# A change to a kernel

A Trainium2 kernel in raw Bass. Each change is traced through the code before it is run; then its result is given, and at the end why.

## The inputs

From the reference program:

~~~python
kernel_name = 'mk_conv_seq_d4_conv_nhwc768_r2_ee526c'
~~~

The reference program's inputs, by name, type and shape:

~~~text
x: float32 [2, 64, 64, 384]
L0_conv_w1: float32 [2, 8, 48, 48]
L0_conv_b1: float32 [2, 8, 48]
L0_conv_w2: float32 [2, 8, 48, 48]
L0_conv_b2: float32 [2, 8, 48]
L1_conv_ln1_g: float32 [384]
L1_conv_ln1_b: float32 [384]
L1_conv_ln2_g: float32 [384]
L1_conv_ln2_b: float32 [384]
L1_conv_w1: float32 [2, 8, 48, 48]
L1_conv_b1: float32 [2, 8, 48]
L1_conv_w2: float32 [2, 8, 48, 48]
L1_conv_b2: float32 [2, 8, 48]
L1_conv_mlp_w1: float32 [384, 1536]
L1_conv_mlp_b1: float32 [1536]
L1_conv_mlp_w2: float32 [1536, 384]
L1_conv_mlp_b2: float32 [384]
L2_conv_w1r: float32 [48, 48]
L2_conv_w1i: float32 [48, 48]
L2_conv_b1: float32 [48, 2]
L2_conv_w2r: float32 [48, 48]
L2_conv_w2i: float32 [48, 48]
L2_conv_b2: float32 [48, 2]
L3_conv_w1: float32 [8, 48, 48, 2]
L3_conv_b1: float32 [8, 48, 2]
L3_conv_w2: float32 [8, 48, 48, 2]
L3_conv_b2: float32 [8, 48, 2]
~~~

## The kernel

This version passes the check below. Parts that the changes do not touch are left out, as marked.

~~~python
from contextlib import ExitStack
import concourse.bass as bass
from concourse import mybir
ALU = mybir.AluOpType
ACT = mybir.ActivationFunctionType
F32 = mybir.dt.float32
F32R = mybir.dt.float32r
P = 128
BATCH, SIDE, CHANNELS = 2, 64, 384
BLOCKS, BLOCK = 8, 48
PAIR = 2 * BLOCK
PAIRS = CHANNELS // PAIR
ROWPAIRS = SIDE * SIDE // P
CHUNK = 4
CHUNKS = ROWPAIRS // CHUNK
HALF = SIDE // 2
HIDDEN = 4 * CHANNELS
KC, HC = CHANNELS // P, HIDDEN // P
TOKENS = 4 * P
TILES = BATCH * SIDE * SIDE // TOKENS
LAG = 2
WPART = 2 * CHANNELS
# ... lines 23 to 25 left out
ONE_GELU = 8.0
LN_EPS = 1e-5
(C_D1, C_ID, C_D2, C_D2A, C_D2B, C_D5, C_D6) = [P * n for n in range(7)]
C_D5P, C_D5P0, C_SIGN = 7 * P, 9 * P, 11 * P
C_COLS = C_SIGN + 5
ROWS = PAIR + 1
SECOND, BIAS = ROWS, ROWS + PAIR
# ... lines 33 to 38 stand in the diff
POST_BESIDE = (((), (1, 2)), ((3,), (4,)), ((5,), (6,)), ((7,), (8, 9)))
F1_BESIDE = ((0,), (1,), (2, 3), (4, 5), (6, 7))
class Layer:
    def __init__(self, index, kh, forward, inverse, act, shrink, norm, chain_base):
        self.index, self.kh = index, kh
        self.forward, self.inverse = forward, inverse
        self.act, self.shrink, self.norm = act, shrink, norm
        if kh == SIDE:
            self.groups = [(0, 1, 1, [(0, SIDE, C_D2A, [0]), (SIDE, SIDE, C_D2B, [0])],
                            [(0, 0, C_D5, SIDE, 0, True, True), (1, 0, C_D5, SIDE, SIDE, True, True)])]
            for s in range(1, HALF, 4):
                n = min(4, HALF - s)
                self.groups.append((s, n, 2, [(0, SIDE, C_D2, [0, 2]), (SIDE, SIDE, C_D2, [1, min(3, n - 1)])],
                                    [(j % 2, j // 2, C_D5, P, j * P, True, True) for j in range(n)]))
        else:
            self.groups = []
            for s in range(0, HALF, 4):
                rows = [(j * HALF, HALF, C_D2A if s + j == 0 else C_D2, [j]) for j in range(4)]
                items = [(j, 0, C_D5P0 if s + j == 0 else C_D5P, 2 * P, 2 * j * P, True, True) for j in range(2)]
                self.groups.append((s, 4, 1, rows, items))
# ... lines 59 to 64 stand in the diff
        body(i, False)
    body(count - 1, True)
def first_of(i):
    return isinstance(i, int) and i == 0
def wait_past(engine, semaphore, value):
    if not isinstance(value, int) or value > 0:
        engine.wait_ge(semaphore, value)
def make_layers():
    layers, base = [], 0
    for index, (kh, fwd, inv, act, shrink, norm) in enumerate([
            (SIDE, 1.0, 1.0 / (SIDE * SIDE), ACT.Relu, True, False),
            (HALF, 1.0 / SIDE, 1.0 / SIDE, ACT.Gelu, False, True),
            (SIDE, 1.0 / SIDE, 1.0 / SIDE, ACT.Relu, True, False),
# ... lines 78 to 83 stand in the diff
    with ExitStack() as ctx:
        def sb(name, shape):
            return ctx.enter_context(nc.sbuf_tensor(name, shape, F32))
        def sbr(name, shape):
            return ctx.enter_context(nc.sbuf_tensor(name, shape, F32R))
        def sem(name):
            return ctx.enter_context(nc.semaphore(name))
        after = [nc.dram_tensor(f"after_{n}", (BATCH, SIDE * SIDE, CHANNELS), F32).ap() for n in range(4)]
        layer_in = [x, after[0], after[2], after[3]]
        layer_out = [after[0], after[1], after[3], out]
        UNIT = ROWPAIRS * PAIR
        const = sb("const", [P, C_COLS])
# ... lines 96 to 110 stand in the diff
        w2h, w2l = sbr("w2h", [P, KC * HIDDEN]), sbr("w2l", [P, KC * HIDDEN])
        with ExitStack() as scope:
            def sb(name, shape, dtype=F32):
                return scope.enter_context(nc.sbuf_tensor(name, shape, dtype))
            with nc.sbuf_tensor("wraw", [P, WPART], F32) as wraw, \
                    nc.sbuf_tensor("st", [P, BATCH * ROWPAIRS, PAIRS, 6], F32) as st:
                pass
            sb("early", [P, 2 * 4 * CHANNELS])
            xs1 = sb("xs1", [P, UNIT])
            res = sb("res", [P, 2, UNIT])
# ... lines 121 to 127 stand in the diff
            v = sb("v", [P, SIDE, 2, HALF])
# ... lines 129 to 134 stand in the diff
                return scope.enter_context(nc.sbuf_tensor(name, shape, dtype))
            xm = sb("xm", [P, 2, 4, CHANNELS])
            g = sb("g", [P, 2, TOKENS])
            gl = sb("gl", [P, 4, TOKENS], F32R)
            xh = sb("xh", [P, 2, 4, CHANNELS])
            om = sb("om", [P, 2, 4, CHANNELS])
# ... lines 141 to 146 stand in the diff
        F6_BANKS = (M2_BANK, F5_BANK)
        TURN_BANKS, MM1_BANKS, MM2_BANKS = (6, 7), (4, 5), (0, 1, 2, 3)
        s_const, s_wts = sem("s_const"), sem("s_wts")
        basis_high, basis_low = sem("basis_high"), sem("basis_low")
        x_loaded = [[sem(f"x_loaded{b}{part}") for part in range(HALVES)] for b in range(BATCH)]
        stored = [[sem(f"stored{b}{part}") for part in range(HALVES)] for b in range(BATCH)]
        w_loaded, w_ready = sem("w_loaded"), sem("w_ready")
# ... lines 154 to 159 stand in the diff
        gcol_ready, shifted = sem("gcol_ready"), sem("shifted")
        centred, gained, ln_step, sum_ready = sem("centred"), sem("gained"), sem("ln_step"), sem("sum_ready")
        st_done, mv_ready, rs_step, rstd_ready = sem("st_done"), sem("mv_ready"), sem("rs_step"), sem("rstd_ready")
        wpart_loaded, wpart_high, wpart_low = sem("wpart_loaded"), sem("wpart_high"), sem("wpart_low")
        m_loaded = [sem("m_loaded0"), sem("m_loaded1")]
        m_stored = [sem("m_stored0"), sem("m_stored1")]
        st2_done, mv2_ready, rs2_step, rstd2_ready = sem("st2_done"), sem("mv2_ready"), sem("rs2_step"), sem("rstd2_ready")
        xh_ready, skip_ready = sem("xh_ready"), sem("skip_ready")
        turned, mt_ready, mt_high, mt_low = sem("turned"), sem("mt_ready"), sem("mt_high"), sem("mt_low")
        mm1_done, g_ready, g_high, g_low = sem("mm1_done"), sem("g_ready"), sem("g_high"), sem("g_low")
        mm2_done, om_ready = sem("mm2_done"), sem("om_ready")
        def basis(col, width=P):
            return const[:, col:col + width]
# ... lines 173 to 180 left out
        def half_view(a, b, i, part):
            n = ROWPAIRS // HALVES
# ... lines 183 to 190 left out
        def _(sp):
            sp.dma_start(const[:, :], consts).then_inc(s_const, 16)
            def load_weights(L, i):
                sp.dma_start(wstage[0:ROWS, :, :],
                             spectral[L.index].rearrange("(g k) p n -> p g k n", k=2)[:, bass.ds(i, 1)]
                             .rearrange("p o k n -> p (o k) n")).then_inc(w_loaded, 16)
            def load_half(L, b, i, part):
                sp.dma_start(half_buffer(xs[b], part),
                             half_view(layer_in[L.index], b, i, part)).then_inc(x_loaded[b][part], 16)
            def spectral_layer(L, loaded, following):
                if not loaded:
                    for part in range(HALVES):
                        load_half(L, 0, 0, part)
                    load_weights(L, 0)
                    for part in range(HALVES):
                        load_half(L, 1, 0, part)
                if L.index == 0:
# ... lines 208 to 214 stand in the diff
                            for part in range(HALVES):
                                sp.wait_ge(stored[0][part], 16 * PAIRS * (L.index + 1))
                            for r in range(2):
                                sp.dma_start(xm[:, r], tile_view(after[1], r)).then_inc(m_loaded[r], 16)
                        for part in range(HALVES):
                            sp.wait_ge(res_ready, CHUNKS * (L.units + b) + HALF_CHUNKS * (part + 1) + i * (2 * CHUNKS))
                            sp.dma_start(half_view(layer_out[L.index], b, i, part),
# ... lines 222 to 224 left out
                            elif following:
                                sp.wait_ge(stored[b][part], 16 * (PAIRS * L.index + 1))
                                load_half(following, b, 0, part)
                iterate(sp, PAIRS, body)
            def split_loads():
                for n in range(2 * WPARTS):
                    if n:
                        sp.wait_ge(wpart_low, n)
                    m = n % WPARTS
                    if n < WPARTS:
                        src = w1[m // 2 * P:(m // 2 + 1) * P, m % 2 * WPART:(m % 2 + 1) * WPART]
                    else:
                        src = w2[2 * m * P:2 * (m + 1) * P, :].rearrange("(k p) n -> p k n", p=P)
                    dst = wraw[:, :] if n < WPARTS else wraw[:, :].rearrange("p (k n) -> p k n", k=2)
                    sp.dma_start(dst, src).then_inc(wpart_loaded, 16)
# ... lines 240 to 250 stand in the diff
                            for n in range(2):
                                sp.wait_ge(m_stored[n], 16 * TILES // (2 * BATCH))
                            for part in range(HALVES):
                                load_half(layers[2], 0, 0, part)
                            load_weights(layers[2], 0)
                        sp.wait_ge(om_ready, 4 * (r + 1) + i * 8)
                        sp.dma_start(tile_view(after[2], 2 * i + r), om[:, r]).then_inc(m_stored[r], 16)
                        if not last:
                            sp.dma_start(xm[:, r], tile_view(after[1], 2 * i + (2 + r))).then_inc(m_loaded[r], 16)
                iterate(sp, TILES // 2, body)
                for r in range(2):
                    sp.wait_ge(m_stored[r], 16 * TILES // 2)
                for part in range(HALVES):
                    load_half(layers[2], 1, 0, part)
            spectral_layer(layers[0], False, layers[1])
            spectral_layer(layers[1], True, None)
            token_mlp_moves()
            spectral_layer(layers[2], True, layers[3])
            spectral_layer(layers[3], True, None)
            for b in range(BATCH):
                for part in range(HALVES):
                    sp.wait_ge(stored[b][part], 16 * PAIRS * 4)
        @block.tensor
        def _(pe):
            pe.wait_ge(s_const, 16)
            pe.wait_ge(basis_low, 1)
            def f1(L, b, i, k):
                if L.norm:
                    pe.wait_ge(centred, CHUNKS * b + k + 1 + i * (2 * CHUNKS))
                    src = res[:, b]
                else:
                    if k % HALF_CHUNKS == 0:
                        pe.wait_ge(x_loaded[b][k // HALF_CHUNKS], 16 * (PAIRS * L.index + 1) + i * 16)
                    src = xs[b]
                if k >= 2:
                    pe.wait_ge(y_ready, CHUNKS * (L.units + b) + k - 1 + i * (2 * CHUNKS))
                for j in range(CHUNK):
                    r = CHUNK * k + j
                    mm = pe.matmul(ps[0:PAIR, F1_BANKS[k % 2], j * P:(j + 1) * P],
                                   src[:, r * PAIR:(r + 1) * PAIR], basis(C_D1), start=True, stop=True)
                mm.then_inc(f1_done, 1)
            def post(L, b, i, t, beside):
# ... lines 293 to 298 left out
                if k >= 0:
# ... lines 300 to 302 left out
                    for m, (d, data) in enumerate([(d6h, vth), (d6h, vtl), (d6l, vth)]):
                        mm = pe.matmul(ps[:, F6_BANKS[k % 2], 0:CHUNK * PAIR], d[:, :], data[:, k % 2, :],
                                       start=m == 0, stop=m == 2)
                    mm.then_inc(f6_done, 1)
                if t < CHUNKS:
                    for j in range(CHUNK):
                        r = 2 * (CHUNK * t + j)
                        mm = pe.transpose(ps[:, TT_BANKS[t % 2], j * PAIR:(j + 1) * PAIR],
                                          v[0:PAIR, r:r + 2].rearrange("p a b c -> p (a b c)"),
                                          ident[0:PAIR, 0:PAIR])
                    mm.then_inc(tt_done, 1)
            def turn(r, i, k):
# ... lines 315 to 318 left out
                for j in range(4):
                    mm = pe.transpose(ps[:, TURN_BANKS[k % 2], j * P:(j + 1) * P],
                                      xh[:, r, j, k * P:(k + 1) * P], ident)
                mm.then_inc(turned, 1)
            def chain(L, b, i, before, after):
                done = L.chain + b * L.n
                step = 2 * L.n
# ... lines 326 to 328 left out
                for t in range(L.n + STAGES - 1):
                    k = t - 5
                    if 0 <= k < L.n:
                        pe.wait_ge(u_ready, done + k + 1 + i * step)
                        if k == 0 and before:
                            pe.wait_ge(res_ready, before_done + before[2] * (2 * CHUNKS))
                        if k >= 1:
                            pe.wait_ge(v_ready, done + k + i * step)
                        for half, pos, col, width, to, first, final in L.groups[k][4]:
                            mm = pe.matmul(ps[0:PAIR, F5_BANK, to:to + width],
                                           u[:, k % 2, half, pos * PAIR:(pos + 1) * PAIR],
                                           basis(col, width), start=first, stop=final)
                        mm.then_inc(f5_done, 1)
                    k = t - 4
                    if 0 <= k < L.n:
                        pe.wait_ge(h_ready, 2 * (done + k + 1) + i * (2 * step))
                        if k == 0 and before:
                            pe.wait_ge(res_ready, before_done - 1 + before[2] * (2 * CHUNKS))
                        npos = L.groups[k][2]
                        to = ps[:, M2_BANK, 0:npos * 2 * PAIR].rearrange("p (a q n c) -> p a q n c", a=2, q=npos, n=2)
                        for pos in range(npos):
                            for n in range(2):
                                mm = pe.matmul(to[:, :, pos, n], h[0:ROWS, k % 2, n, pos * P:(pos + 1) * P],
                                               w[0:ROWS, n, SECOND:BIAS].rearrange("p (a c) -> p a c", a=2),
                                               start=True, stop=True)
# ... lines 354 to 366 stand in the diff
                        pe.wait_ge(zs_ready, done + k + 1 + i * step)
                        for pos in range(L.groups[k][2]):
                            for n in range(2):
                                at, to = (2 * pos + n) * PAIR, (2 * n + pos) * P
                                mm = pe.transpose(ps[0:PAIR, T2_BANK, to:to + P], zs[:, k % 2, at:at + PAIR], ident)
                        mm.then_inc(t2_done, 1)
                    k = t - 1
                    if 0 <= k < L.n:
                        pe.wait_ge(z_ready, done + k + 1 + i * step)
                        npos = L.groups[k][2]
                        to = ps[:, F2_BANK, 0:npos * 2 * PAIR].rearrange("p (q n a c) -> p q n a c", q=npos, n=2, a=2)
                        src = z[:, k % 2, :].rearrange("p (s n c) -> p s n c", n=2, c=BLOCK)
                        for ri in range(2):
                            for p0, rows, col, slots in L.groups[k][3]:
                                stop = slots[-1] + 1
                                by = slots[1] - slots[0] if len(slots) > 1 else 1
                                mm = pe.matmul(to[p0:p0 + rows, :, :, ri], basis(col + ri * SIDE, rows),
                                               src[:, slots[0]:stop:by], start=True, stop=True)
                        mm.then_inc(f2_done, 1)
# ... lines 386 to 389 left out
                    if k < L.n:
# ... lines 391 to 395 left out
                        s0, slots = L.groups[k][0:2]
                        for j in range(slots):
                            mm = pe.transpose(ps[:, T_BANK, j * PAIR:(j + 1) * PAIR],
                                              y[0:PAIR, s0 + j].rearrange("p a b -> p (a b)"),
                                              ident[0:PAIR, 0:PAIR])
                        mm.then_inc(t_done, 1)
# ... lines 402 to 409 left out
            def spectral_layer(L, previous, following):
                if not previous:
                    for k in range(CHUNKS):
                        f1(L, 0, 0, k)
                    if L.index > 0:
                        pe.wait_ge(om_ready, 4 * TILES)
                def body(i, last):
                    before = (previous, 1, PAIRS - 1) if first_of(i) else (L, 1, i - 1)
# ... lines 418 to 420 left out
                iterate(pe, PAIRS, body)
                if not following:
                    for t in range(POST_STEPS):
                        post(L, 1, PAIRS - 1, t, False)
            def token_mlp():
                def first(r, i, n):
# ... lines 427 to 430 left out
                    for k in range(KC):
                        at = slice(k * HIDDEN + n * P, k * HIDDEN + (n + 1) * P)
                        for m, (a, b) in enumerate([(w1h, mth), (w1h, mtl), (w1l, mth)]):
                            mm = pe.matmul(ps[:, MM1_BANKS[n % 2], :], a[:, at], b[:, r, k, :],
                                           start=k == 0 and m == 0, stop=k == KC - 1 and m == 2)
                    mm.then_inc(mm1_done, 1)
                def second(r, i, n):
# ... lines 438 to 440 left out
                    at = slice(n * CHANNELS, (n + 1) * CHANNELS)
                    for j in range(4):
                        part = slice(j * P, (j + 1) * P)
                        for m, (a, b) in enumerate([(gh, w2h), (gh, w2l), (gl, w2h)]):
                            mm = pe.matmul(ps[:, MM2_BANKS[j], 0:CHANNELS], a[:, n % 4, part], b[:, at],
                                           start=n == 0 and m == 0, stop=n == HC - 1 and m == 2)
                        if n == HC - 1:
                            mm.then_inc(mm2_done, 1)
# ... lines 449 to 459 left out
                pe.wait_ge(res_ready, CHUNKS * layers[2].units)
                iterate(pe, TILES // 2, body)
            spectral_layer(layers[0], None, layers[1])
            spectral_layer(layers[1], layers[0], None)
            token_mlp()
            spectral_layer(layers[2], None, layers[3])
            spectral_layer(layers[3], layers[2], None)
        @block.scalar
        def _(act):
            def f1(L, b, i, k):
                act.wait_ge(f1_done, CHUNKS * (L.units + b) + k + 1 + i * (2 * CHUNKS))
                r = 2 * CHUNK * k
                to = y[0:PAIR].rearrange("p k a r -> p r a k")[:, r:r + 2 * CHUNK]
                src = ps[0:PAIR, F1_BANKS[k % 2], :].rearrange("p (r a k) -> p r a k", a=2, k=HALF)
                if not L.norm:
                    act.activation(to, src, ACT.Copy).then_inc(y_ready, 1)
# ... lines 476 to 478 left out
                act.activation(to, src, ACT.Identity, scale=gcol[0:PAIR, 0:1]).then_inc(y_ready, 1)
# ... lines 480 to 483 left out
            def post(L, b, i, t):
                if t < CHUNKS:
                    act.wait_ge(tt_done, CHUNKS * (L.units + b) + t + 1 + i * (2 * CHUNKS))
                    act.activation(vth[:, t % 2, :], ps[:, TT_BANKS[t % 2], 0:CHUNK * PAIR],
                                   ACT.Copy).then_inc(vt_high, 1)
            def turn(r, i, k):
                act.wait_ge(turned, KC * r + k + 1 + i * (2 * KC))
                act.activation(mt[:, k, :], ps[:, TURN_BANKS[k % 2], :], ACT.Identity,
                               scale=colp[:, HC + k:HC + k + 1],
                               bias=colp[:, HC + KC + k:HC + KC + k + 1]).then_inc(mt_ready, 1)
            def chain(L, b, i, before, after):
                done = L.chain + b * L.n
                step = 2 * L.n
                if before:
                    post(*before, 0)
                for t in range(L.n + STAGES - 1):
                    k = t - 5
                    if 0 <= k < L.n:
                        act.wait_ge(f5_done, done + k + 1 + i * step)
                        s0, slots = L.groups[k][0:2]
                        act.activation(v[0:PAIR].rearrange("p r a k -> p k a r")[:, s0:s0 + slots],
                                       ps[0:PAIR, F5_BANK, 0:slots * P].rearrange("p (k a r) -> p k a r", a=2, r=SIDE),
                                       ACT.Copy, scale=L.inverse).then_inc(v_ready, 1)
                    k = t - 3
                    if 0 <= k < L.n:
                        act.wait_ge(m1_done, done + k + 1 + i * step)
                        width = L.groups[k][2] * P
                        for n in range(2):
                            act.activation(h[0:ROWS, k % 2, n, 0:width],
                                           ps[0:ROWS, M1_BANK, n * 2 * P:n * 2 * P + width],
                                           L.act, bias=w[0:ROWS, n, BIAS:W_COLS]).then_inc(h_ready, 1)
                    k = t - 2
# ... lines 516 to 522 stand in the diff
                        for p in POST_BESIDE[t][0]:
                            post(*before, p)
                    k = t
                    if k < L.n:
                        act.wait_ge(t_done, done + k + 1 + i * step)
                        n = L.groups[k][1] * PAIR
                        act.activation(z[:, k % 2, 0:n], ps[:, T_BANK, 0:n], ACT.Copy).then_inc(z_ready, 1)
                    if before and t < len(POST_BESIDE):
                        for p in POST_BESIDE[t][1]:
                            post(*before, p)
                    if after and t >= L.n:
                        for p in F1_BESIDE[t - L.n]:
# ... lines 535 to 541 stand in the diff
                        act.activation(wpart(w1h, w2h, t - SPLIT_AT), wraw[:, :], ACT.Copy).then_inc(wpart_high, 1)
            def spectral_layer(L, previous, following):
                if not previous:
                    for k in range(CHUNKS):
                        f1(L, 0, 0, k)
                def body(i, last):
                    before = (previous, 1, PAIRS - 1) if first_of(i) else (L, 1, i - 1)
                    after = (L, 0, i + 1) if not last else (following, 0, 0)
                    chain(L, 0, i, before if before[0] else None, (L, 1, i))
                    chain(L, 1, i, (L, 0, i), after if after[0] else None)
                iterate(act, PAIRS, body)
                if not following:
                    for t in range(POST_STEPS):
                        post(L, 1, PAIRS - 1, t)
            def token_mlp():
                def first(r, i, n):
                    act.wait_ge(mm1_done, HC * r + n + 1 + i * (2 * HC))
                    wait_past(act, g_low, HC * r + n - 1 + i * (2 * HC))
                    act.activation(g[:, n % 2, :], ps[:, MM1_BANKS[n % 2], :], ACT.Gelu,
# ... lines 561 to 571 left out
                act.wait_ge(res_ready, CHUNKS * layers[2].units)
                iterate(act, TILES // 2, body)
            spectral_layer(layers[0], None, layers[1])
            spectral_layer(layers[1], layers[0], None)
            token_mlp()
            spectral_layer(layers[2], None, layers[3])
            spectral_layer(layers[3], layers[2], None)
        @block.vector
        def _(dve):
            dve.wait_ge(s_const, 16)
            dve.tensor_copy(d6h[:, :], basis(C_D6)).then_inc(basis_high, 1)
            dve.wait_ge(basis_high, 1)
            dve.tensor_tensor(d6l[:, :], basis(C_D6), d6h[:, :], ALU.subtract).then_inc(basis_low, 1)
            def chain(L, b, i, before, extra):
# ... lines 586 to 592 stand in the diff
                    k = t - 4
                    if 0 <= k < L.n:
                        dve.wait_ge(m2_done, done + k + 1 + i * step)
                        n = L.groups[k][2] * PAIR
                        if L.shrink:
                            dve.tensor_scalar(clamp[:, 0:2 * n], ps[:, M2_BANK, 0:2 * n], LAMBDA, -LAMBDA,
                                              ALU.min, ALU.max).then_inc(clamped, 1)
                            dve.wait_ge(clamped, shrunk + k + 1 + i * step)
                        for half in range(2):
                            rows = slice(half * SIDE, (half + 1) * SIDE)
                            for ri in range(2):
                                at = slice(ri * n, (ri + 1) * n)
                                to = u[ri * SIDE:(ri + 1) * SIDE, k % 2, half, 0:n]
                                if L.shrink:
                                    ins = dve.tensor_tensor(to, ps[rows, M2_BANK, at], clamp[rows, at], ALU.subtract)
# ... lines 608 to 613 stand in the diff
                        n = L.groups[k][2] * 2 * PAIR
                        dve.tensor_scalar(zs[:, k % 2, 0:n], ps[:, F2_BANK, 0:n],
                                          L.forward, None, ALU.mult).then_inc(zs_ready, 1)
                    if before and t < len(POST_BESIDE):
                        for p in POST_BESIDE[t][0] + POST_BESIDE[t][1]:
                            post(*before, p)
                    if before and before[0].index == 0:
# ... lines 621 to 625 left out
            def split(n):
                dve.wait_ge(wpart_high, n + 1)
                dve.tensor_tensor(wpart(w1l, w2l, n), wraw[:, :], wpart(w1h, w2h, n),
                                  ALU.subtract).then_inc(wpart_low, 1)
            def aggregate(b, part):
                n = ROWPAIRS // HALVES
                dve.wait_ge(st_done, (2 * PAIRS - 1 + b) * ROWPAIRS)
                for r in range(b * ROWPAIRS + part * n, b * ROWPAIRS + (part + 1) * n):
                    dve.bn_aggr(mv[:, r, :], st[:, r].rearrange("p a b -> p (a b)")).then_inc(mv_ready, 1)
            def centre(b, i, k):
                if k % HALF_CHUNKS == 0:
                    part = k // HALF_CHUNKS
                    dve.wait_ge(x_loaded[b][part], 16 * (PAIRS + 1) + i * 16)
                    dve.wait_ge(stored[b][part], 16 * PAIRS + i * 16)
                if k == 0:
                    if first_of(i):
                        dve.wait_ge(mv_ready, (b + 1) * ROWPAIRS)
                        dve.wait_ge(rstd_ready, b + 1)
                for r in range(k * CHUNK, (k + 1) * CHUNK):
                    at, row = slice(r * PAIR, (r + 1) * PAIR), b * ROWPAIRS + r
                    ins = dve.tensor_scalar(res[:, b, at], xs[b][:, at], mv[:, row, 0:1], rstd[:, row:row + 1],
                                            ALU.subtract, ALU.mult)
                ins.then_inc(centred, 1)
            def post(L, b, i, t):
                base = CHUNKS * (L.units + b)
                k = t - POST_SKEW
                if k == 0:
                    if L.norm:
                        dve.wait_ge(sum_ready, b + 1 + i * 2)
                    else:
                        for part in range(HALVES):
                            dve.wait_ge(x_loaded[b][part], 16 * (PAIRS * L.index + 1) + i * 16)
                    if not L.norm and not (L.index == 0 and first_of(i)):
                        for part in range(HALVES):
                            dve.wait_ge(stored[b][part], 16 * PAIRS * L.index + i * 16)
                if k >= 0:
                    dve.wait_ge(f6_done, base + k + 1 + i * (2 * CHUNKS))
                    at = slice(k * CHUNK * PAIR, (k + 1) * CHUNK * PAIR)
                    dve.tensor_tensor(res[:, b, at], ps[:, F6_BANKS[k % 2], 0:CHUNK * PAIR], xs[b][:, at],
                                      ALU.add).then_inc(res_ready, 1)
                if t < CHUNKS:
                    dve.wait_ge(vt_high, base + t + 1 + i * (2 * CHUNKS))
                    dve.tensor_tensor(vtl[:, t % 2, :], ps[:, TT_BANKS[t % 2], 0:CHUNK * PAIR], vth[:, t % 2, :],
                                      ALU.subtract).then_inc(vt_low, 1)
            def unit_statistics(b, i, k):
                dve.wait_ge(res_ready, CHUNKS * b + k + 1 + i * (2 * CHUNKS))
                for r in range(k * CHUNK, (k + 1) * CHUNK):
                    dve.bn_stats(st[:, b * ROWPAIRS + r, i if isinstance(i, int) else bass.ds(i, 1), :],
                                 res[:, b, r * PAIR:(r + 1) * PAIR]).then_inc(st_done, 1)
# ... lines 675 to 685 stand in the diff
                for j in range(4):
                    dve.tensor_scalar(xh[:, r, j, :], xm[:, r, j, :], mv2[:, r, j, 0:1], rstd2[:, r, j:j + 1],
                                      ALU.subtract, ALU.mult).then_inc(xh_ready, 1)
            def split_input(r, i, k):
                dve.wait_ge(mt_ready, KC * r + k + 1 + i * (2 * KC))
                dve.tensor_copy(mth[:, r, k, :], mt[:, k, :]).then_inc(mt_high, 1)
                dve.wait_ge(mt_high, KC * r + k + 1 + i * (2 * KC))
                dve.tensor_tensor(mtl[:, r, k, :], mt[:, k, :], mth[:, r, k, :],
                                  ALU.subtract).then_inc(mt_low, 1)
            def spectral_layer(L, previous, following):
# ... lines 696 to 698 left out
                def body(i, last):
                    first, second = {}, {}
                    if L.index == 0 and first_of(i):
                        first = {SPLIT_AT + t: [lambda t=t: split(t)] for t in range(2 * WPARTS)}
# ... lines 703 to 710 left out
                    if L.index == 0 and last:
                        second = centre_steps(0, 0)
                        second.update({4 + part: [lambda part=part: aggregate(0, part)] for part in range(HALVES)})
                    before = (previous, 1, PAIRS - 1) if first_of(i) else (L, 1, i - 1)
                    chain(L, 0, i, before if before[0] else None, first)
                    chain(L, 1, i, (L, 0, i), second)
                iterate(dve, PAIRS, body)
                if not following:
                    for t in range(POST_STEPS):
                        post(L, 1, PAIRS - 1, t)
                        if L.norm and t < KC:
                            split_input(0, 0, t)
            def token_mlp():
                def split_hidden(r, i, n):
                    dve.wait_ge(g_high, HC * r + n + 1 + i * (2 * HC))
                    dve.tensor_tensor(gl[:, n % 4, :], g[:, n % 2, :], gh[:, n % 4, :],
                                      ALU.subtract).then_inc(g_low, 1)
                def results(r, i):
                    if r == 0 and first_of(i):
                        for part in range(HALVES):
                            dve.wait_ge(stored[1][part], 16 * PAIRS * 2)
                    dve.wait_ge(skip_ready, r + 1 + i * 2)
                    wait_past(dve, m_stored[r], i * 16)
                    for j in range(4):
                        dve.wait_ge(mm2_done, 4 * r + j + 1 + i * 8)
                        dve.tensor_tensor(om[:, r, j, :], ps[:, MM2_BANKS[j], 0:CHANNELS], xm[:, r, j, :],
                                          ALU.add).then_inc(om_ready, 1)
# ... lines 738 to 752 left out
            spectral_layer(layers[0], None, layers[1])
            spectral_layer(layers[1], layers[0], None)
            token_mlp()
            spectral_layer(layers[2], None, layers[3])
            spectral_layer(layers[3], layers[2], None)
        @block.gpsimd
        def _(pool):
            pool.memset(power[:, :], -0.5).then_inc(rs_step, 1)
            pool.memset(eps[:, :], LN_EPS).then_inc(rs_step, 1)
            pool.wait_ge(s_const, 16)
            def weights(L, i):
                pool.wait_ge(w_loaded, 16 * (PAIRS * L.index + 1) + i * 16)
                wait_past(pool, m2_done, L.chain + i * (2 * L.n))
                real = C_SIGN + (1 if L.act == ACT.Gelu else 0)
                imag = SECOND + BLOCK
                src, to = wstage[0:ROWS], w[0:ROWS]
                pool.tensor_tensor(to[:, :, 0:BLOCK], src[:, :, 0:BLOCK],
                                   const[0:ROWS, C_SIGN:C_SIGN + 1].unsqueeze(1).to_broadcast([ROWS, 2, BLOCK]),
                                   ALU.mult).then_inc(w_ready, 1)
                pool.tensor_copy(to[:, :, BLOCK:ROWS], src[:, :, BLOCK:ROWS]).then_inc(w_ready, 1)
                pool.tensor_scalar(to[:, :, SECOND:imag], src[:, :, SECOND:imag], const[0:ROWS, real:real + 1], None,
                                   ALU.mult).then_inc(w_ready, 1)
                if L.act == ACT.Gelu:
                    pool.tensor_scalar(to[:, :, imag:BIAS], src[:, :, imag:BIAS],
                                       const[0:ROWS, C_SIGN + 2:C_SIGN + 3], None, ALU.mult).then_inc(w_ready, 1)
# ... lines 778 to 783 stand in the diff
                pool.tensor_tensor(gcol[0:PAIR, :], lncol[0:PAIR, bass.ds(i, 1), :].rearrange("p o a -> p (o a)"),
                                   const[0:PAIR, C_SIGN + 3:C_SIGN + 5], ALU.mult).then_inc(gcol_ready, 1)
            def gain(b, i):
                rv = res[:, b, :].rearrange("p (r c) -> p r c", c=PAIR)
                gain = lnrow[:, 0:1, bass.ds(i * PAIR, PAIR)].to_broadcast([P, ROWPAIRS, PAIR])
                pool.wait_ge(f1_done, CHUNKS * (layers[1].units + b + 1) + i * (2 * CHUNKS))
                pool.tensor_tensor(rv, rv, gain, ALU.mult).then_inc(gained, 1)
            def residual(b, i):
                xv = xs[b][:, :].rearrange("p (r c) -> p r c", c=PAIR)
                rv = res[:, b, :].rearrange("p (r c) -> p r c", c=PAIR)
                shift = lnrow[:, 1:2, bass.ds(i * PAIR, PAIR)].to_broadcast([P, ROWPAIRS, PAIR])
                pool.wait_ge(gained, b + 1 + i * 2)
                pool.tensor_tensor(xv, xv, rv, ALU.add).then_inc(ln_step, 1)
                pool.wait_ge(ln_step, b + 1 + i * 2)
                pool.tensor_tensor(xv, xv, shift, ALU.add).then_inc(sum_ready, 1)
            def spectral_layer(L, previous, following):
                def body(i, last):
                    if L.norm:
                        gain(1, i)
                        residual(1, i)
                    if not last:
                        if L.norm:
                            norm_columns(i + 1)
                        weights(L, i + 1)
                        if L.norm:
                            gain(0, i + 1)
# ... lines 810 to 816 stand in the diff
                        if following.norm:
                            gain(0, 0)
                            root(1)
                            residual(0, 0)
                if not previous:
                    weights(L, 0)
                iterate(pool, PAIRS, body)
# ... lines 824 to 838 stand in the diff
                with pool.Fori(0, TILES // 2) as i:
                    root2(0, i)
                    root2(1, i)
            spectral_layer(layers[0], None, layers[1])
            spectral_layer(layers[1], layers[0], None)
            token_mlp()
            spectral_layer(layers[2], None, layers[3])
            spectral_layer(layers[3], layers[2], None)
def host_constants():
    import numpy as np
    n, f = np.arange(SIDE), 2 * np.pi / SIDE
# ... lines 850 to 852 left out
    d1 = np.kron(np.eye(2), col.reshape(SIDE, SIDE))
    inv = 2 * col.transpose(1, 2, 0)
    inv[:, 0] /= 2
    d6 = np.kron(np.eye(2), inv.reshape(SIDE, SIDE))
    c, s = np.cos(f * np.outer(n, n)), np.sin(f * np.outer(n, n))
    o = np.zeros((SIDE, SIDE))
# ... lines 859 to 862 left out
    def pair(first):
        m = np.zeros((2, 2, HALF, 2, 2 * SIDE))
        for slot, d in enumerate((first, d5)):
            m[:, slot, :, slot, :] = d.reshape(2, SIDE, 2 * SIDE)[:, :HALF]
        return m.reshape(P, 4 * SIDE)
    sign = np.ones((P, 5))
    sign[BLOCK:PAIR, 0:2] = -1
    sign[ONE_ROW, 1:3] = 1 / ONE_GELU
    sign[:, 4] = SIDE
    return np.concatenate([d1, np.eye(P), d2, d2a, d2b, d5, d6, pair(d5), pair(d5a), sign],
                          1).astype(np.float32)
def pack_spectral(w1, b1, w2, b2, one):
    import numpy as np
    t = np.zeros((BLOCKS, ROWS, W_COLS), np.float32)
    for row in range(2):
        rows = slice(row * BLOCK, (row + 1) * BLOCK)
        for to in range(2):
            t[:, rows, to * BLOCK:(to + 1) * BLOCK] = w1[row ^ to]
            t[:, rows, SECOND + to * BLOCK:SECOND + (to + 1) * BLOCK] = w2[row ^ to]
        t[:, ONE_ROW, SECOND + row * BLOCK:SECOND + (row + 1) * BLOCK] = b2[row]
# ... lines 883 to 885 left out
def kernel(**inputs):
# ... lines 887 to 901 left out
    arrays = {
        "x": a["x"].reshape(BATCH, SIDE * SIDE, CHANNELS),
# ... lines 904 to 906 left out
        "lncol": np.stack([a["L1_conv_ln1_g"], a["L1_conv_ln1_b"]], 1).reshape(PAIRS, PAIR, 2).transpose(1, 0, 2),
# ... lines 908 to 911 left out
        "b2": a["L1_conv_mlp_b2"],
# ... lines 913 to 916 left out
    out = nc.dram_tensor("out", (BATCH, SIDE * SIDE, CHANNELS), F32, kind="ExternalOutput").ap()
    build(nc, *args, out)
    r = run_bass_kernel_spmd(nc, [arrays], core_ids=[0])
    return np.asarray(r.results[0]["out"]).reshape(BATCH, SIDE, SIDE, CHANNELS)
~~~

## The check

Each version is built for the chip and then run in the instruction-level simulator with its race detector on. The run must end, and the outputs must be finite and agree with the reference within bounds. A version can fail by a data race, a semaphore race, a deadlock, NaN or inf, wrong values, a read of memory that it has not written, or a refusal by the build. The simulator fills memory that was never written with NaN and refuses most reads of bytes that still belong to an earlier tile.

## Change 1, to the kernel above

~~~diff
--- before.py
+++ after.py
@@ -33,6 +33,7 @@
 W_COLS = BIAS + 1
 HALVES = 2
 HALF_CHUNKS = CHUNKS // HALVES
+W_STEPS = 8
 STAGES = 6
 POST_SKEW = 2
 POST_STEPS = CHUNKS + POST_SKEW
@@ -59,6 +60,8 @@
         self.units = index * 2 * PAIRS
         self.chain = chain_base
         self.n = len(self.groups)
+        self.split = kh == SIDE
+        self.skip = 0
 def iterate(engine, count, body):
     body(0, False)
     with engine.Fori(1, count - 1) as i:
@@ -78,6 +81,8 @@
             (SIDE, 1.0 / SIDE, 1.0 / SIDE, ACT.Relu, True, False)]):
         layers.append(Layer(index, kh, fwd, inv, act, shrink, norm, base))
         base += 2 * PAIRS * layers[-1].n
+        if index > 1:
+            layers[-1].skip = 2 * PAIRS * layers[1].n
     return layers
 def build(nc, x, consts, spectral, ln1, lncol_in, cols, w1, w2, b2, out):
     layers = make_layers()
@@ -96,15 +101,14 @@
         lnrow = sb("lnrow", [P, 2, CHANNELS])
         lncol = sb("lncol", [P, PAIRS, 2])
         gcol = sb("gcol", [P, 2])
-        b2row = sb("b2row", [P, CHANNELS])
         colp = sb("colp", [P, HC + 2 * KC])
-        stat = sb("stat", [P, 2, 4, 6])
+        stat = sb("stat", [P, 4, 6])
         mv = sb("mv", [P, BATCH * ROWPAIRS, 2])
         rstd = sb("rstd", [P, BATCH * ROWPAIRS])
         mv2 = sb("mv2", [P, 2, 4, 2])
         rstd2 = sb("rstd2", [P, 2, 4])
-        power = sb("power", [P, BATCH * ROWPAIRS])
-        eps = sb("eps", [P, BATCH * ROWPAIRS])
+        power = sb("power", [P, 1])
+        eps = sb("eps", [P, 1])
         counts = sb("counts", [P, 4])
         d6h, d6l = sbr("d6h", [P, P]), sbr("d6l", [P, P])
         w1h, w1l = sbr("w1h", [P, KC * HIDDEN]), sbr("w1l", [P, KC * HIDDEN])
@@ -121,7 +125,9 @@
             y = sb("y", [P, HALF, 2, SIDE])
             z = sb("z", [P, 2, 4 * PAIR])
             zs = sb("zs", [P, 2, 4 * PAIR])
-            zf = sb("zf", [P, 2, 2, 2 * P])
+            with nc.sbuf_tensor("zf", [P, 2, 2, 2 * P], F32) as zf:
+                pass
+            zfh, zfl = sb("zfh", [P, 2, 2, 2 * P], F32R), sb("zfl", [P, 2, 2, 2 * P], F32R)
             h = sb("h", [P, 2, 2, 2 * P])
             clamp = sb("clamp", [P, 4 * PAIR])
             u = sb("u", [P, 2, 2, 2 * PAIR])
@@ -129,6 +135,7 @@
             vth, vtl = sb("vth", [P, 2, CHUNK * PAIR], F32R), sb("vtl", [P, 2, CHUNK * PAIR], F32R)
             wstage = sb("wstage", [P, 2, W_COLS])
             w = sb("w", [P, 2, W_COLS])
+            wh, wl = sb("wh", [P, 2, ROWS], F32R), sb("wl", [P, 2, ROWS], F32R)
             xs = (sb("xs0", [P, UNIT]), xs1)
         with ExitStack() as scope:
             def sb(name, shape, dtype=F32):
@@ -141,6 +148,7 @@
             mt = sb("mt", [P, KC, TOKENS])
             mth, mtl = sb("mth", [P, 2, KC, TOKENS], F32R), sb("mtl", [P, 2, KC, TOKENS], F32R)
             gh = sb("gh", [P, 4, TOKENS], F32R)
+            b2row = sb("b2row", [P, CHANNELS])
         ps = ctx.enter_context(nc.psum_tensor("ps", [P, 8, 512], F32))
         T_BANK, F2_BANK, T2_BANK, M1_BANK, M2_BANK, F5_BANK = range(6)
         F1_BANKS = TT_BANKS = (6, 7)
@@ -154,6 +162,7 @@
         f1_done, t_done, f2_done, m1_done = sem("f1_done"), sem("t_done"), sem("f2_done"), sem("m1_done")
         m2_done, f5_done, tt_done, f6_done = sem("m2_done"), sem("f5_done"), sem("tt_done"), sem("f6_done")
         y_ready, z_ready, zf_ready, h_ready = sem("y_ready"), sem("z_ready"), sem("zf_ready"), sem("h_ready")
+        zf_low = sem("zf_low")
         clamped, u_ready, v_ready = sem("clamped"), sem("u_ready"), sem("v_ready")
         vt_high, vt_low, res_ready = sem("vt_high"), sem("vt_low"), sem("res_ready")
         t2_done, zs_ready = sem("t2_done"), sem("zs_ready")
@@ -208,7 +217,7 @@
                     split_loads()
                 def body(i, last):
                     if not last or following:
-                        sp.wait_ge(w_ready, 5 * (PAIRS * L.index + 1) + i * 5)
+                        sp.wait_ge(w_ready, W_STEPS * (PAIRS * L.index + 1) + i * W_STEPS)
                         load_weights(following if last else L, 0 if last else i + 1)
                     for b in range(BATCH):
                         if L.index == 1 and last and b == 1:
@@ -240,11 +249,11 @@
                 sp.dma_start(lnrow[:, :, :], ln1.rearrange("a c -> (a c)").partition_broadcast(P)
                              .rearrange("p (a c) -> p a c", a=2)).then_inc(s_wts, 16)
                 sp.dma_start(lncol[0:PAIR, :, :], lncol_in).then_inc(s_wts, 16)
-                sp.dma_start(b2row[:, :], b2.partition_broadcast(P)).then_inc(s_wts, 16)
                 sp.dma_start(colp[:, :], cols).then_inc(s_wts, 16)
             def token_mlp_moves():
                 for part in range(HALVES):
                     sp.wait_ge(stored[1][part], 16 * PAIRS * 2)
+                sp.dma_start(b2row[:, :], b2.partition_broadcast(P)).then_inc(s_wts, 16)
                 def body(i, last):
                     for r in range(2):
                         if last and r == 1:
@@ -354,13 +363,19 @@
                         mm.then_inc(m2_done, 1)
                     k = t - 3
                     if 0 <= k < L.n:
-                        pe.wait_ge(zf_ready, done + k + 1 + i * step)
+                        if L.split:
+                            pe.wait_ge(zf_low, done - L.skip + k + 1 + i * step)
+                        else:
+                            pe.wait_ge(zf_ready, done + k + 1 + i * step)
                         if k == 0 and b == 0:
-                            pe.wait_ge(w_ready, 5 * (PAIRS * L.index + 1) + i * 5)
+                            pe.wait_ge(w_ready, W_STEPS * (PAIRS * L.index + 1) + i * W_STEPS)
                         width = L.groups[k][2] * P
                         for n in range(2):
-                            mm = pe.matmul(ps[0:ROWS, M1_BANK, n * 2 * P:n * 2 * P + width], w[0:PAIR, n, 0:ROWS],
-                                           zf[0:PAIR, k % 2, n, 0:width], start=True, stop=True)
+                            to = ps[0:ROWS, M1_BANK, n * 2 * P:n * 2 * P + width]
+                            parts = [(wh, zfh), (wh, zfl), (wl, zfh)] if L.split else [(w, zf)]
+                            for m, (weight, data) in enumerate(parts):
+                                mm = pe.matmul(to, weight[0:PAIR, n, 0:ROWS], data[0:PAIR, k % 2, n, 0:width],
+                                               start=m == 0, stop=m == len(parts) - 1)
                         mm.then_inc(m1_done, 1)
                     k = t - 2
                     if 0 <= k < L.n:
@@ -516,7 +531,7 @@
                     if 0 <= k < L.n:
                         act.wait_ge(t2_done, done + k + 1 + i * step)
                         width = L.groups[k][2] * P
-                        act.activation(zf[0:PAIR, k % 2, :, 0:width],
+                        act.activation((zfh if L.split else zf)[0:PAIR, k % 2, :, 0:width],
                                        ps[0:PAIR, T2_BANK, :].rearrange("p (n m) -> p n m", n=2)[:, :, 0:width],
                                        ACT.Copy).then_inc(zf_ready, 1)
                     if before and t < len(POST_BESIDE):
@@ -535,7 +550,7 @@
                             f1(*after, p)
                     if L.norm and not after and 0 <= t - L.n - 1 < KC:
                         if t == L.n + 1:
-                            act.wait_ge(s_wts, 64)
+                            act.wait_ge(s_wts, 48)
                         turn(0, 0, t - L.n - 1)
                     if L.index == 0 and b == 0 and first_of(i) and 0 <= t - SPLIT_AT < 2 * WPARTS:
                         act.wait_ge(wpart_loaded, 16 * (t - SPLIT_AT + 1))
@@ -586,7 +601,7 @@
                 done = L.chain + b * L.n
                 step = 2 * L.n
                 urgent = L.norm or isinstance(i, int) and i == PAIRS - 1
-                shrunk = done if L.index == 0 else done - 2 * PAIRS * layers[1].n
+                shrunk = done - L.skip
                 if before:
                     post(*before, 0)
                 for t in range(L.n + STAGES - 1):
@@ -608,6 +623,13 @@
                                 else:
                                     ins = dve.tensor_copy(to, ps[rows, M2_BANK, at])
                         ins.then_inc(u_ready, 1)
+                    k = t - 2
+                    if 0 <= k < L.n and L.split:
+                        dve.wait_ge(zf_ready, done + k + 1 + i * step)
+                        width = L.groups[k][2] * P
+                        dve.tensor_tensor(zfl[0:PAIR, k % 2, :, 0:width],
+                                          ps[0:PAIR, T2_BANK, :].rearrange("p (n m) -> p n m", n=2)[:, :, 0:width],
+                                          zfh[0:PAIR, k % 2, :, 0:width], ALU.subtract).then_inc(zf_low, 1)
                     k = t - 1
                     if 0 <= k < L.n:
                         dve.wait_ge(f2_done, done + k + 1 + i * step)
@@ -675,11 +697,11 @@
             def statistics(r, i):
                 dve.wait_ge(m_loaded[r], 16 + i * 16)
                 for j in range(4):
-                    dve.bn_stats(stat[:, r, j, :], xm[:, r, j, :]).then_inc(st2_done, 1)
+                    dve.bn_stats(stat[:, j, :], xm[:, r, j, :]).then_inc(st2_done, 1)
                 dve.wait_ge(st2_done, 4 * (r + 1) + i * 8)
-                dve.tensor_copy(counts[:, :], stat[:, r, :, 0])
+                dve.tensor_copy(counts[:, :], stat[:, :, 0])
                 for j in range(4):
-                    dve.bn_aggr(mv2[:, r, j, :], stat[:, r, j, :]).then_inc(mv2_ready, 1)
+                    dve.bn_aggr(mv2[:, r, j, :], stat[:, j, :]).then_inc(mv2_ready, 1)
             def normalise(r, i):
                 dve.wait_ge(mv2_ready, 4 * (r + 1) + i * 8)
                 dve.wait_ge(rstd2_ready, r + 1 + i * 2)
@@ -778,6 +800,13 @@
                 else:
                     pool.tensor_copy(to[:, :, imag:BIAS], src[:, :, imag:BIAS]).then_inc(w_ready, 1)
                 pool.tensor_copy(to[:, :, BIAS:], src[:, :, BIAS:]).then_inc(w_ready, 1)
+                high = wh[0:PAIR]
+                pool.tensor_tensor(high[:, :, 0:BLOCK], src[0:PAIR, :, 0:BLOCK],
+                                   const[0:PAIR, C_SIGN:C_SIGN + 1].unsqueeze(1).to_broadcast([PAIR, 2, BLOCK]),
+                                   ALU.mult).then_inc(w_ready, 1)
+                pool.tensor_copy(high[:, :, BLOCK:ROWS], src[0:PAIR, :, BLOCK:ROWS]).then_inc(w_ready, 1)
+                pool.wait_ge(w_ready, W_STEPS * (PAIRS * L.index + 1) - 1 + i * W_STEPS)
+                pool.tensor_tensor(wl[0:PAIR], to[0:PAIR, :, 0:ROWS], high, ALU.subtract).then_inc(w_ready, 1)
             def norm_columns(i):
                 if not first_of(i):
                     pool.wait_ge(shifted, i * 2)
@@ -810,7 +839,7 @@
                             residual(0, i + 1)
                     elif following:
                         if following.norm:
-                            pool.wait_ge(s_wts, 64)
+                            pool.wait_ge(s_wts, 48)
                             norm_columns(0)
                             root(0)
                         weights(following, 0)
@@ -824,15 +853,16 @@
             def root(b):
                 at = slice(b * ROWPAIRS, (b + 1) * ROWPAIRS)
                 pool.wait_ge(mv_ready, (b + 1) * ROWPAIRS)
-                pool.tensor_tensor(rstd[:, at], mv[:, at, 1], eps[:, at], ALU.add).then_inc(rs_step, 1)
+                pool.tensor_tensor(rstd[:, at], mv[:, at, 1], eps[:, :].to_broadcast([P, ROWPAIRS]), ALU.add).then_inc(rs_step, 1)
                 pool.wait_ge(rs_step, 3 + b)
-                pool.tensor_tensor(rstd[:, at], rstd[:, at], power[:, at], ALU.pow).then_inc(rstd_ready, 1)
+                pool.tensor_tensor(rstd[:, at], rstd[:, at], power[:, :].to_broadcast([P, ROWPAIRS]), ALU.pow).then_inc(rstd_ready, 1)
             def token_mlp():
                 def root2(r, i):
                     pool.wait_ge(mv2_ready, 4 * (r + 1) + i * 8)
-                    pool.tensor_tensor(rstd2[:, r, :], mv2[:, r, :, 1], eps[:, 0:4], ALU.add).then_inc(rs2_step, 1)
+                    pool.tensor_tensor(rstd2[:, r, :], mv2[:, r, :, 1], eps[:, :].to_broadcast([P, 4]), ALU.add).then_inc(rs2_step, 1)
                     pool.wait_ge(rs2_step, r + 1 + i * 2)
-                    pool.tensor_tensor(rstd2[:, r, :], rstd2[:, r, :], power[:, 0:4], ALU.pow).then_inc(rstd2_ready, 1)
+                    pool.tensor_tensor(rstd2[:, r, :], rstd2[:, r, :], power[:, :].to_broadcast([P, 4]), ALU.pow).then_inc(rstd2_ready, 1)
+                    pool.wait_ge(s_wts, 64)
                     pool.wait_ge(xh_ready, 4 * (r + 1) + i * 8)
                     pool.tensor_tensor(xm[:, r], xm[:, r], b2row[:, :].unsqueeze(1).to_broadcast([P, 4, CHANNELS]),
                                        ALU.add).then_inc(skip_ready, 1)
~~~

### Trace

1. The hunks in order:
   - `W_STEPS = 8`.
   - `Layer.split` (kh == SIDE: layers 0, 2, 3) and `Layer.skip` (layers 2, 3).
   - `b2row` leaves the common area; `stat` shrinks to one slot; `power` and `eps` become [P,1].
   - `zf` becomes a released name with `zfh`/`zfl` (F32R) after it; `wh`/`wl` are added; `b2row` goes last in the second scope; semaphore `zf_low` is new.
   - SP: `w_ready` multiples of 8; the `b2row` DMA moves into `token_mlp_moves`.
   - PE: M1 uses three F32R products in split layers and waits `zf_low`.
   - ACT: T2 goes to `zfh` or `zf`; `s_wts` wait 48.
   - DVE: `shrunk = done - L.skip`; a new subtract into `zfl`; `stat` without r.
   - Pool: three more weight steps, `s_wts` 48, broadcast `eps`/`power`, wait `s_wts` 64 in `root2`.

2. Space, since the total is near the limit.
   - Common bytes per partition: const 5652, lnrow 3072, lncol 32, gcol 8, colp 72, stat 96, mv 512, rstd 256, mv2 64, rstd2 32, power 4, eps 4, counts 16, d6h+d6l 1024, four weights 73728. Sum 84572.
   - First scope: early 12288, xs1 12288, res 24576, y 16384, z 3072, zs 3072, zfh 4096, zfl 4096, h 4096, clamp 1536, u 3072, v 16384, vth+vtl 6144, wstage 1552, w 1552, wh 776, wl 776, xs0 12288. Sum 128048.
   - Total 212620. The Trainium skill's SBUF page gives about 208 KiB usable, so little more than 200 are free. Rounding each tensor up to 32 B would add 212, giving 212832. It still fits, narrowly.

3. Does `zf` alias correctly? It is 4096 B, released at once, and `zfh` of equal size takes its place. The same idiom serves `wraw` and `st`. Layer 1 writes and reads `zf` only; layers 0, 2, 3 write and read `zfh`/`zfl`. Every byte range has a writer under the name that is read.

4. `zf_low` counts. n is 9 for SIDE layers (1 + 8 groups), 8 for layer 1. Layer 0, b=0, i=0, k=0 waits 1. Middle trip i=2, b=1, k=4: 9+4+1+36 = 50, which is the 50th increment. Last: 9+8+1+54 = 72. Layer 2: chain 72+64 = 136, skip 64, first wait 73. Layer 3: chain 208, minus 64, plus 1 = 145, after 144 increments. `zf_ready` still counts all layers, and both DVE and layer 1's PE use unshifted `done`. `shrunk` equals its old value in layers 0, 2, 3, where shrink holds.

5. Could T2_BANK collide? ACT reads it, then increments `zf_ready`; DVE waits for that before reading. PE's next T2 write (k+1, step k+3) follows M1(k), which waits `zf_low` for k. Both reads are over.

6. Are `zfh`/`zfl` slots overwritten early? ACT writes slot k%2 after `t2_done` for k. That transpose is issued after M1(k-1), and matmuls complete in program order. With n=9, slot 0 is used at k=8 and again by the next chain's k=0, whose transpose also follows M1(8).

7. Deadlock: DVE at step t waits `zf_ready`(t-2), ACT step t, fed by T2(t-2) on PE step t, which needs `zs_ready`(t-2) from DVE step t-1. PE reaches it past M1(t-3), needing `zf_low`(t-3) from DVE step t-1. M2(t-4) needs ACT step t-1. ACT does T2 before its posts of step t. No cycle.

8. Weights: old increments per unit were 5; two high writes make 7, then `wl` is 8. The wait `8*(PAIRS*index+1) - 1 + 8*i` is 7 for the first unit and 15 for the second, so all writes of `w` and `high` are finished. The overwrite of `wh`/`wl` is held by `wait_past(pool, m2_done, ...)`, covering every M1 of the previous unit. SP reloads `wstage` at 8, and PE reads at 8. Shapes are [96,2,97] on all three operands.

9. Is the F32R product legal? K=96, M=97, N=128 or 256, PSUM start partition 0, within one bank. `wh`'s second half starts at 388 B, 4-byte aligned. Writers write F32R tensors, as `d6h` and `vtl` do. The odd M=97 is new for F32R; the Trainium skill does not state an evenness rule, so this remains open. Each n group finishes before the next start flag, so cleared bits lose no sum.

10. `b2row` placement: xm 12288, g 16384, gl 24576, xh 36864, om 49152, mt 55296, mth 67584, mtl 79872, gh 88064, then b2row to 89600. In the first scope u spans 85504–88576 and v 88576–104960. The DMA follows `stored[1]` at 128, thus `res_ready`, `f6_done` and every read of u and v. Layer 2 writes u only after `results`, which waits `skip_ready`; v follows through `f5_done`. Reloads of xs0 and wstage lie above 111104.

11. `s_wts`: three DMAs give 48. Can the fourth DMA meet the 48 waits? Its issue needs layer 1's last stores, which need ACT's later posts and Pool's norm work, so both waits have passed. The 64 wait then needs all four.

12. Could the 64 wait stall layer 1? Pool signals `rstd2_ready` for r=0 before it; r=1 comes after. A cycle needs DVE to run `normalise(1, 0)` before layer 1's last posts. Lines 703–710 are left out; the printed tail of layer 1 turns and splits only r=0, so nothing printed needs r=1 there.

13. One-slot `stat`: `bn_stats` for the next r overwrites what `bn_aggr` just read. Both are DVE, and the vector page says the next op starts once the pipe empties; the `mv2_ready` wait in `normalise` stands between each r's `bn_aggr` and the next `bn_stats`, so the reads are over. The write-to-read pairs retain the `st2_done` wait: 4, 8, 12.

14. `eps`/`power`: memset [P,1], read with step 0 over 32 or 4 columns, same values, same ops. Pool lanes stay in their own partitions, and `rs_step` 3+b is unchanged.

15. Weighing: the counts, bank order and aliases close. The riskiest new access is DVE's read of T2_BANK beside the next transpose, closed by `pe.wait_ge(zf_low, ...)`. Residual risks are the few free bytes, the odd F32R width and the unseen DVE order. A pass is expected.

Verdict before the run: it passes the check (chance of passing: 80 in 100).

### Result

The version passed the check.

## Why change 1 passed

A near version deadlocked:

~~~text
DeadlockException: Deadlock detected!
simulate(): machine quiescent with 37 timeline(s) still parked — deadlock:
  core 0 I-13679: parked on SemWait { wait: SyncWait { sync_type: semaphore, id: 158, ant_name: Some("turned"), wait_mode: sem_ge_imm, wait_value: Some(1), wait_reg: None }, receive_overhead_ns: 8 }
  core 0 I-18200: parked on SemWait { wait: SyncWait { sync_type: semaphore, id: 155, ant_name: Some("rstd2_ready"), wait_mode: sem_ge_imm, wait_value: Some(1), wait_reg: None }, receive_overhead_ns: 7 }
[cut]
~~~

From that version to this one:

~~~diff
--- before.py
+++ after.py
@@ -863,8 +863,8 @@
                     pool.wait_ge(rs2_step, r + 1 + i * 2)
                     pool.tensor_tensor(rstd2[:, r, :], rstd2[:, r, :], power[:, :].to_broadcast([P, 4]), ALU.pow).then_inc(rstd2_ready, 1)
+                    pool.wait_ge(s_wts, 64)
                     pool.wait_ge(xh_ready, 4 * (r + 1) + i * 8)
                     pool.tensor_tensor(xm[:, r], xm[:, r], b2row[:, :].unsqueeze(1).to_broadcast([P, 4, CHANNELS]),
                                        ALU.add).then_inc(skip_ready, 1)
-                pool.wait_ge(s_wts, 64)
                 with pool.Fori(0, TILES // 2) as i:
                     root2(0, i)
~~~

The easiest break is the moved `b2row` load. Its DMA, the fourth on `s_wts`, is issued only after SP passes `sp.wait_ge(stored[1][part], 16 * PAIRS * 2)`, so 64 cannot arrive before layer 1's last stores. Those need `res_ready` from the last posts. DVE runs the MLP's first normalisation before them, and ACT runs `turn(0, 0, ...)` inside the last chain, before its trailing `post(L, 1, PAIRS - 1, t)`.

This version puts `pool.wait_ge(s_wts, 64)` after the `pow` that increments `rstd2_ready`, just before `b2row` is read. Pool therefore releases r=0 first. `xh_ready`, the turn and the posts follow, then the stores and the DMA.

The near version waits for 64 before `root2(0, i)`. The message shows `rstd2_ready` parked at 1, likely DVE in `normalise(0, 0)`, and `turned` at 1, likely ACT in `turn(0, 0, 0)`. The loop is Pool on `s_wts`, SP on `res_ready` for the last stores and so short of its `stored[1]` wait, the posts on DVE and ACT, then back to Pool. Pool's and SP's parked waits would be in the cut part. The rule comes from the code: a wait must not stand ahead of an increment that its own producer needs. The DVE placement is in left-out lines, but the message supports it.

The trace in hindsight. The forecast was right. Step 12 decided it: "Pool signals `rstd2_ready` for r=0 before it". It rested partly on left-out DVE lines; the pass settles that nothing there needs r=1 early.
Step 13 is false in "the next op starts once the pipe empties": the vector page adds that a next op which is not held starts earlier. The one-slot `stat` reuse passes in the simulator; on a chip it is not run.
Recounted and correct: 84572 + 128048 = 212620, the 212 bytes of rounding, the waits 50, 72, 73 and 145, the weight waits 7 and 15, and the `b2row` range 88064–89600.
The result settles the doubts about space and about the odd F32R width for this build.

To carry over. When a load is moved behind a late store, trace from its semaphore wait through the producer's own prerequisites, and check that the waiting engine has already issued every increment they need.
